# A change to a kernel

A Trainium2 kernel in raw Bass. Each change is traced through the code before it is run; then its result is given, and at the end why.

## The inputs

From the reference program:

~~~python
kernel_name = 'mk_cond_resid_d2_seqx_r2_c85c95'
~~~

The reference program's inputs, by name, type and shape:

~~~text
x: float32 [8, 512, 512]
cond_1024: float32 [8, 512]
L0_cond_base_layer: float32 [512, 512]
L0_cond_w1: float32 [512, 512]
L0_cond_b1: float32 [512]
L0_cond_w2: float32 [512, 8192]
L0_cond_b2: float32 [8192]
L0_cond_ln_g: float32 [512]
L0_cond_ln_b: float32 [512]
L1_cond_router_W: float32 [1024, 8]
L1_cond_router_bias: float32 [8]
L1_cond_w1: float32 [512, 1024]
L1_cond_w3: float32 [512, 1024]
L1_cond_w2: float32 [1024, 512]
L1_cond_W1e: float32 [8, 512, 512]
L1_cond_W2e: float32 [8, 512, 512]
~~~

## The kernel

This version passes the check below. Parts that the changes do not touch are left out, as marked.

~~~python
from contextlib import ExitStack
import concourse.bass as bass
from concourse import mybir
ALU = mybir.AluOpType
ACT = mybir.ActivationFunctionType
F32 = mybir.dt.float32
F32R = mybir.dt.float32r
I32 = mybir.dt.int32
U32 = mybir.dt.uint32
AX = mybir.AxisListType.X
ds = bass.ds
P = 128
TOPK = 2
LN_EPS = 1e-5
GATE_EPS = 1e-9
CH = 512
ROW, EROW, LAST = range(3)
COLS = 3
def build(nc, x, cond, base, cw1, cb1, cw2, cb2, ln_g, ln_b, rw, rb, w1, w3, w2, w1e, w2e, out):
    NB, T, D = x.shape
    KC = D // P
    TT = T // P
    HS = w1.shape[1]
    HC = HS // P
    E, _, HE = w1e.shape
    RK = cw2.shape[1] // (2 * D)
    N = NB * T
    NT = N // P
    GR = TT * P
# ... lines 30 to 32 left out
    PIECES = (2 * KC * HS + HC * D) // PIECE
    GROUPS_MAX = (N * TOPK + E * (GR - 1)) // GR
    SURE = N * TOPK // GR
    TAB = -(-(GROUPS_MAX + 1) // 8) * 8
    assert NB == 8 and T == D == HE == CH and TT == KC == 4 and E == 8 and HS == 1024 and RK == 8
    EARLY = 2
# ... lines 39 to 41 left out
    LOW, SCORES, STACK = 32, 64, 96
    KS = 72
    GB = 2
    GT = GB * TT
# ... lines 46 to 54 stand in the diff
    ys_d = nc.dram_tensor("ys_d", (GROUPS_MAX * GR, D), F32, kind="Internal").ap()
    x_view = x.rearrange("b (t p) d -> p (b t) d", p=P)
    x1_view = x1_d.rearrange("(n p) d -> p n d", p=P)
    out_view = out.rearrange("b (t p) d -> p (b t) d", p=P)
# ... lines 59 to 64 left out
    def row_bc(v, parts):
        return v.rearrange("(a n) -> a n", a=1).broadcast_to([parts, v.shape[0]])
    with ExitStack() as ctx:
        def sb(name, shape, dt=F32, where=ctx):
            return where.enter_context(nc.sbuf_tensor(name, shape, dt))
        def sem(name):
            return ctx.enter_context(nc.semaphore(name))
        M = [ctx.enter_context(nc.psum_tensor(f"M{i}", [P, CH], F32)) for i in range(4)]
        K = [ctx.enter_context(nc.psum_tensor(f"K{i}", [P, CH], F32)) for i in range(2)]
        L = ctx.enter_context(nc.psum_tensor("L", [P, CH], F32))
        Rb = ctx.enter_context(nc.psum_tensor("Rb", [P, CH], F32))
        U = K
        V = [L, Rb]
        G = K + V
# ... lines 79 to 82 left out
        WP, TP, SP_, XWP = M[2], M[3], L, Rb
        with ExitStack() as st:
            w2c = sb("w2c", [P, RING, KC, CC], F32, st)
            with ExitStack() as z:
# ... lines 87 to 94 left out
            XTB = sb("XTB", [P, KC, RK, 2, NB], F32, st)
        with ExitStack() as st:
# ... lines 97 to 99 left out
        with ExitStack() as st:
            sb("piece_hold", [P, KC * QC], F32, st)
            stkb = sb("stkb", [KS, D], F32R, st)
        with ExitStack() as st:
# ... lines 104 to 109 stand in the diff
            bh = sb("bh", [P, KC, D], F32R, st)
            bl = sb("bl", [P, KC, D], F32R, st)
            xtok = sb("xtok", [P, TT, D], F32, st)
            x1tok5 = sb("x1tok5", [P, TT, D], F32, st)
        w2h = sb("w2h", [P, HC, D], F32R)
        w2l = sb("w2l", [P, HC, D], F32R)
# ... lines 116 to 123 left out
        pos_all = sb("pos_all", [P, NT * TOPK])
        pos_int = sb("pos_int", [P, NT * TOPK], I32)
        ypos = sb("ypos", [P, NT * TOPK], I32)
        gate_all = sb("gate_all", [P, NT * TOPK])
        pos_fix = sb("pos_fix", [P, TT * TOPK], I32)
# ... lines 129 to 136 left out
        with ExitStack() as st:
# ... lines 138 to 143 left out
            msk = sb("msk", [P, GT, TOPK, E], F32, st)
            tk = sb("tk", [P, GT, TOPK, E], F32, st)
            sg = sb("sg", [P, GT * TOPK], F32, st)
            mkE = sb("mkE", [P, E, GT + 2], F32, st)
            pre = sb("pre", [P, E, GT + 2], F32, st)
            keep = sb("keep", [P, E, GT + 2], F32, st)
            at = sb("at", [P, E, GT + 1], F32, st)
        tw = sb("tw", [P, 12, E])
        twi = sb("twi", [P, 4, E], I32)
# ... lines 153 to 159 stand in the diff
        x1h = sb("x1h", [P, KC, T], F32R)
        x1l = sb("x1l", [P, KC, T], F32R)
        with ExitStack() as st:
            with ExitStack() as z:
                XW = sb("XW", [P, D], F32, z)
# ... lines 165 to 167 left out
            with ExitStack() as z:
# ... lines 169 to 172 left out
        with ExitStack() as st:
            hg = sb("hg", [P, 2, T], F32, st)
            yo = sb("yo", [P, TT, D], F32, st)
        slf = sb("slf", [P, 2, T])
        gTh = sb("gTh", [P, 2, T], F32R)
        gTl = sb("gTl", [P, 2, T], F32R)
# ... lines 179 to 207 left out
        with ExitStack() as st:
# ... lines 209 to 216 left out
            hTl = sb("hTl", [P, KC, GR], F32R, st)
            e2raw = sb("e2raw", [P, KC, D], F32, st)
        with ExitStack() as st:
            xres = sb("xres", [P, TT, D], F32, st)
# ... lines 221 to 228 stand in the diff
        w2c_in = [sem(f"w2c_in{i}") for i in range(RING)]
        wraw_in = [sem(f"wraw_in{i}") for i in range(2)]
        base_in = [sem(f"base_in{k}") for k in range(KC)]
        consts = sem("consts")
        waited = {e.engine: sem(f"waited_{n}") for n, e in
                  (("sp", nc.sync), ("pool", nc.gpsimd), ("dve", nc.vector), ("act", nc.scalar), ("pe", nc.tensor))}
# ... lines 235 to 250 left out
        xw_out = sem("xw_out")
# ... lines 252 to 258 left out
        sb_in = [sem(f"sb_in{i}") for i in range(2)]
# ... lines 260 to 294 left out
        pad_out = sem("pad_out")
        tabs = sem("tabs")
        dt_ = sem("dt")
        dy = sem("dy")
# ... lines 299 to 306 stand in the diff
                self.g_lo = sem(f"g_lo_{tag}")
# ... lines 308 to 313 stand in the diff
        xr_in = sem("xr_in")
        xt_f = sem("xt_f")
        xg_hi = sem("xg_hi")
        xg_lo = sem("xg_lo")
# ... lines 318 to 322 left out
        e2_lo = sem("e2_lo")
# ... lines 324 to 328 left out
        y_sb = sem("y_sb")
        y_out = [sem(f"y_out{i}") for i in range(2)]
        xq_in = sem("xq_in")
        xq_turned = sem("xq_turned")
        xres_in = sem("xres_in")
        xf_hi = sem("xf_hi")
        xf_lo = sem("xf_lo")
        pos_f = sem("pos_f")
        y_in = sem("y_in")
        gate_f = sem("gate_f")
        acc = sem("acc")
        comb = sem("comb")
# ... lines 341 to 357 left out
        K_USES = [("x", 0, 0), ("x", 0, 1), ("x", 0, 3)] + [("x", b, t) for b in range(1, NB) for t in range(TT)]
# ... lines 359 to 363 left out
        def k_free(eng, kind, b, t):
            n = K_AT[kind, b, t] - 2
            if n >= 0:
                was, wb, wt = K_USES[n]
# ... lines 368 to 379 left out
        def value(eng, col, at_, hi, lo=0):
            alone(eng)
            return eng.value_load(tab_i[0:1, ds(at_ * COLS + col, 1)], min_val=lo, max_val=hi)
        H_FREE, Y_FREE, YO_FREE = 2, KC, 16
        def groups(eng, body):
            last = value(eng, LAST, 0, GROUPS_MAX - 1, 1)
# ... lines 386 to 389 left out
        def alone(eng):
            eng.sem_inc(waited[eng.engine], 1)
        def acc_before(m):
            return m * (2 * TT) if isinstance(m, int) and m <= 1 else m * (2 * TT) - TT
        def first(b):
            return isinstance(b, int) and b == 0
# ... lines 396 to 408 left out
        def ffn_act(act, ffn, b, none, after={}, amid={}):
            for h in range(HC):
                n = b * HC + h
                act.wait_ge(ffn.u_ps, n + 1)
                if h >= 2 or not none:
                    act.wait_ge(ffn.g_lo, n - 1)
                nc.scalar.activation(slf[:, h % 2], U[h % 2][:], ACT.Silu).then_inc(ffn.silu, 1)
                if h in amid:
                    amid[h]()
                act.wait_ge(ffn.g_f, n + 1)
                before(act, ffn, b, h, none)
                nc.scalar.copy(gTh[:, h % 2], slf[:, h % 2]).then_inc(ffn.g_hi, 1)
                if h in after:
                    after[h]()
        def ffn_dve(dve, ffn, b, after={}, amid={}):
            for h in range(HC):
                n = b * HC + h
                dve.wait_ge(ffn.silu, n + 1)
                dve.wait_ge(ffn.v_ps, n + 1)
                nc.vector.tensor_tensor(slf[:, h % 2], V[h % 2][:], slf[:, h % 2], ALU.mult).then_inc(ffn.g_f, 1)
                if h in amid:
                    amid[h]()
                dve.wait_ge(ffn.g_hi, n + 1)
                nc.vector.tensor_tensor(gTl[:, h % 2], slf[:, h % 2], gTh[:, h % 2].bitcast(F32),
                                        ALU.subtract).then_inc(ffn.g_lo, 1)
                if h in after:
                    after[h]()
        def load_piece(sp, n):
# ... lines 437 to 439 left out
            if n % 3 < 2:
                src = (w1, w3)[n % 3].rearrange("(k p) c -> p k c", p=P)[:, :, n // 3 * QC:(n // 3 + 1) * QC]
# ... lines 442 to 446 left out
        def ranks(g):
            if g == NG - 1:
                return M[TT - 1][:, 0:(GT + 1) * E]
            at_ = 2 * GT * E + (g % 2) * (GT + 1) * E
            return Rb[:, at_:at_ + (GT + 1) * E]
# ... lines 452 to 457 stand in the diff
                sp.dma_start(dst, src).then_inc(small_in, 16)
            for t in range(TT):
                sp.dma_start(xtok[:, t], x_view[:, t, :]).then_inc(x_in[t], 16)
# ... lines 461 to 469 left out
            def load_x(b, t):
                home, landed, _ = x_home(b)
# ... lines 472 to 558 left out
            def load_rows(g):
                row = value(sp, ROW, g, E * REGION - GR)
                rows = xs_d[ds(row, GR), :].rearrange("(n t) (j f) -> j t n f", t=32, j=4)
# ... lines 562 to 587 left out
            last = value(sp, LAST, 0, GROUPS_MAX - 1, SURE - 1)
# ... lines 589 to 605 left out
            def load_quarters(b):
                alone(sp)
                rows = quarters(b + F0)
                for j in range(4):
                    sp.dma_start(xq[32 * j:32 * j + 32].rearrange("p t i f -> p (t i) f"), rows[j]).then_inc(xq_in, 16)
            load_quarters(0)
            store_y(last, 0)
            store_y(last, 1)
            sp.wait_ge(acc, TT)
            sp.wait_ge(x1_out[HELD], 32)
            sp.dma_start(xres[:], x1_view[:, HELD * TT:(HELD + 1) * TT, :]).then_inc(xres_in, 16)
            sp.wait_ge(xq_turned, TT)
            load_quarters(1)
            sp.wait_ge(comb, TT)
            sp.dma_start(out_view[:, KEPT * TT:(KEPT + 1) * TT, :], total[:]).then_inc(out_st, 16)
            sp.wait_ge(acc, acc_before(1) + TT)
            sp.dma_start(xres[:], x1_view[:, F0 * TT:(F0 + 1) * TT, :]).then_inc(xres_in, 16)
            sp.wait_ge(comb, 2 * TT)
            sp.dma_start(out_view[:, HELD * TT:(HELD + 1) * TT, :], total[:]).then_inc(out_st, 16)
            def fblock(b, ends):
                sp.wait_ge(acc, acc_before(b + 1) + TT)
# ... lines 627 to 633 stand in the diff
                sp.dma_start(out_view[:, ds(b * TT + (F0 - 1) * TT, TT), :], total[:]).then_inc(out_st, 16)
                for t in range(TT if ends else 0):
                    sp.wait_ge(comb, (b + 2) * TT + t + 1)
                    sp.dma_start(out_view[:, (b + F0) * TT + t:(b + F0) * TT + t + 1, :], total[:, t:t + 1]).then_inc(out_st, 16)
            with sp.Fori(1, NF - 1) as b:
                fblock(b, False)
            fblock(NF - 1, True)
            sp.wait_ge(out_st, 16 * (NB - 1 + TT))
        @block.gpsimd
        def _(pool):
            nc.gpsimd.memset(ident[:], 0.0).then_inc(consts, 1)
            nc.gpsimd.memset(ones[:], 1.0).then_inc(consts, 1)
            pool.wait_ge(consts, 2)
            nc.gpsimd.affine_select(out=ident[:], in_=ident[:], compare_op=ALU.not_equal, fill=1.0, base=0,
                                    pattern=[[-1, P]], channel_multiplier=1).then_inc(consts, 1)
            pool.wait_ge(base_lo, KC)
            nc.gpsimd.affine_select(out=upper[:], in_=ones[:], compare_op=ALU.is_gt, fill=0.0, base=0,
                                    pattern=[[1, P]], channel_multiplier=-1).then_inc(consts, 1)
            nc.gpsimd.iota(iota8[:], pattern=[[1, E]], base=0, channel_multiplier=0,
                           allow_small_or_imprecise_dtypes=True).then_inc(consts, 1)
# ... lines 654 to 673 left out
            def load_factors(home, blocks, landed):
                alone(pool)
                for rows, src in (((0, RK), xwh_rows), ((RK, 2 * RK), xwh_rows), ((2 * RK, 3 * RK), xwl_rows),
                                  ((LOW, LOW + RK), xwh_rows)):
                    pool.dma_start(home[rows[0]:rows[1]], src[1][:, blocks]).then_inc(landed, 16)
            pool.wait_ge(xw_hi, 1)
            alone(pool)
            pool.dma_start(xwh_d, XWh[:]).then_inc(xw_out, 16)
            pool.wait_ge(xw_lo, 1)
            alone(pool)
            pool.dma_start(xwl_d, XWl[:]).then_inc(xw_out, 16)
            pool.wait_ge(consts, 17)
            pool.wait_ge(xw_out, 32)
            load_factors(SB, slice(0, EARLY), sb_in[0])
            load_factors(SBx, slice(EARLY, NB), sb_in[1])
            for b in range(NB):
                pool.wait_ge(pos_rdy, b // GB + 1)
                x1_ready(pool, b)
                alone(pool)
                for t in range(TT):
                    for k in range(TOPK):
                        c = (b * TT + t) * TOPK + k
# ... lines 696 to 701 stand in the diff
            pool.wait_ge(ys_zero, 16 * (GROUPS_MAX - SURE))
            for s in range(2):
                pool.wait_ge(y_out[s], last * 16 + (16 + YO_FREE))
            pool.wait_ge(y_ps, last * TT + (TT + Y_FREE))
            alone(pool)
            def gather(b, m):
                nc.gpsimd.tensor_copy(pos_fix[:], ypos[:, ds(b * (TT * TOPK), TT * TOPK)]).then_inc(pos_f, 1)
                pool.wait_ge(pos_f, m + 1)
                if not (isinstance(m, int) and m == 0):
                    pool.wait_ge(comb, m * TT)
                alone(pool)
                for c in range(TT * TOPK):
# ... lines 714 to 716 left out
                    ).then_inc(y_in, 16)
                pool.wait_ge(y_in, (m + 1) * (16 * TT * TOPK))
            gather(KEPT, 0)
# ... lines 720 to 723 left out
        def _(act):
# ... lines 725 to 821 left out
            def cut_e1(g, m):
# ... lines 823 to 826 left out
                nc.scalar.copy(e1h[:, :, cols], e1raw[:, :, cols]).then_inc(e1_hi, 1)
            def cut_e2(g, m):
                act.wait_ge(e2_in, g * 16 + 16)
                act.wait_ge(y_ps, g * TT + Y_FREE)
                nc.scalar.copy(e2h[:, m], e2raw[:, m]).then_inc(e2_hi, 1)
            def cut_x(g, t):
                act.wait_ge(xt_f, g * TT + t + 1)
                if first(g):
                    act.wait_ge(S.v_ps, 2 * HC)
                else:
                    act.wait_ge(h_ps, g * KC)
                nc.scalar.copy(x1h[:, :, t * P:(t + 1) * P], xt[:, t % 2]).then_inc(xg_hi, 1)
            def gelu(g, m):
                act.wait_ge(h_ps, g * KC + m + 1)
                act.wait_ge(ht_lo, g * KC + (m - 1 + H_FREE))
                nc.scalar.activation(hg[:, m % 2], G[m][:], ACT.Gelu).then_inc(h_g, 1)
                act.wait_ge(h_g, g * KC + m + 1)
                act.wait_ge(y_ps, g * TT + Y_FREE)
                nc.scalar.copy(hTh[:, m], hg[:, m % 2]).then_inc(ht_hi, 1)
            def keep_y(g, t):
# ... lines 847 to 855 stand in the diff
            first_rows = {HC - 1: lambda: (cut_x(0, 0), cut_x(0, 1))}
            first_e1 = {2: lambda: (cut_e1(0, 0), cut_e1(0, 1)), 3: lambda: (cut_e1(0, 2), cut_e1(0, 3))}
            ffn_act(act, S, 1, False, first_e1, first_rows)
            act.sem_inc(y_sb, Y_FREE)
            cut_x(0, 2)
            cut_x(0, 3)
            act.wait_ge(S.g_lo, 2 * HC)
            nc.scalar.activation(gelu_on[:], iotap[:], ACT.Gelu).then_inc(a0, 1)
            def pass_group(g, n):
# ... lines 865 to 876 left out
                gelu(g, 3)
                if n is not None:
                    cut_e1(n, 3)
# ... lines 880 to 903 stand in the diff
                n[0] += 1
                ins.then_inc(dt_, 1)
                dve.wait_ge(dt_, n[0])
            tt, ts, red = nc.vector.tensor_tensor, nc.vector.tensor_scalar, nc.vector.tensor_reduce
            cnt, nt, ends, past, rows, t9 = (tw[:, i] for i in (0, 1, 2, 3, 4, 9))
            col = [tab[:, i:i + 1] for i in range(COLS)]
            tmp = [tw[:, 10, i:i + 1] for i in range(2)]
            link(nc.vector.scalar_tensor_tensor(out=cnt, in0=iota8[:], scalar=-float(REGION), in1=taken[:],
                                                op0=ALU.mult, op1=ALU.add))
            link(ts(twi[:, 0], cnt, float(GR - 1), None, ALU.add))
            link(ts(twi[:, 0], twi[:, 0], 9, None, ALU.logical_shift_right))
            link(nc.vector.tensor_copy(nt, twi[:, 0]))
            link(nc.vector.tensor_tensor_scan(ends, ones[:, 0:E], nt, 0.0, ALU.mult, ALU.add))
            link(ts(past, ends, iotap[:, 0:1], None, ALU.is_le))
            link(red(tmp[1], past, AX, ALU.add))
            link(ts(col[EROW], tmp[1], float(E - 1), float(KC), ALU.min, ALU.mult))
            link(ts(rows, nt, -float(GR), float(REGION), ALU.mult, ALU.add))
            link(tt(rows, rows, past, ALU.mult))
# ... lines 922 to 928 left out
        def rows_in_ys(dve):
            n = [0]
            def link(ins):
                n[0] += 1
                ins.then_inc(dy, 1)
                dve.wait_ge(dy, n[0])
            tt, ts = nc.vector.tensor_tensor, nc.vector.tensor_scalar
# ... lines 936 to 942 left out
        def gate_weights(dve):
            n = [0]
            def link(ins):
                n[0] += 1
                ins.then_inc(gates, 1)
                dve.wait_ge(gates, n[0])
            tt, ts = nc.vector.tensor_tensor, nc.vector.tensor_scalar
# ... lines 950 to 962 left out
        def _(dve):
            tt, ts = nc.vector.tensor_tensor, nc.vector.tensor_scalar
            n0 = [0]
            def link(ins):
                n0[0] += 1
                ins.then_inc(d0, 1)
                dve.wait_ge(d0, n0[0])
# ... lines 970 to 984 left out
            def st_lo(b):
                dve.wait_ge(s_hi, b + 1)
                rows = slice(LOW, LOW + RK)
# ... lines 988 to 1228 left out
            for t in range(TT):
                dve.wait_ge(S.sum_ps, t + 1)
                for j in range(4):
                    own = x1tok[i][:, t].rearrange("p (j c f) -> p j c f", j=4, c=KC)[:, j]
                    ins = nc.vector.scalar_tensor_tensor(
# ... lines 1234 to 1269 left out
            last = groups(dve, pass_group)
            def prepare(b, m):
                nc.vector.tensor_copy(gate_fix[:], gate_all[:, ds(b * (TT * TOPK), TT * TOPK)]).then_inc(gate_f, 1)
                dve.wait_ge(gate_f, m + 1)
                dve.wait_ge(xres_in, m * 16 + 16)
                if not first(m):
                    dve.wait_ge(out_st, m * 16)
            def fused(t, part, scale, n, done_):
                if n is not None:
                    dve.wait_ge(acc, n)
                    ins = nc.vector.scalar_tensor_tensor(out=total[:, t], in0=part, scalar=scale, in1=total[:, t],
                                                         op0=ALU.mult, op1=ALU.add)
                else:
                    for j in range(4):
                        ins = nc.vector.scalar_tensor_tensor(
# ... lines 1285 to 1287 left out
                            op0=ALU.mult, op1=ALU.add)
                ins.then_inc(done_, 1)
            def add_shared(t, of, n, done_):
                if isinstance(of, int) and of == 0:
                    dve.wait_ge(S.sum_ps, TT + t + 1)
                else:
                    dve.wait_ge(F.sum_ps, of * TT - 2 * TT + (t + 1))
                fused(t, M[t][:], 1.0 / 3, n, done_)
# ... lines 1296 to 1339 stand in the diff
        def _(pe):
            mm = nc.tensor.matmul
            def mm3(o, ah, al, bh_, bl_, start, stop):
                mm(o, ah, bh_, start=start, stop=False)
                mm(o, ah, bl_, start=False, stop=False)
                return mm(o, al, bh_, start=False, stop=stop)
            def turn8(dst, at_, src, k):
                return nc.tensor.transpose(dst[:, at_ + k * 8:at_ + (k + 1) * 8], src[:, k * P:(k + 1) * P], ident[0:8, 0:8])
            def xtr_part(b, t, c):
# ... lines 1349 to 1353 left out
                bank = k_bank("x", b, t)
                last_mm = nc.tensor.transpose(bank[:, c * P:(c + 1) * P], home[:, t, c * P:(c + 1) * P], ident[:])
                if c == KC - 1:
                    last_mm.then_inc(xt_ps, 1)
# ... lines 1358 to 1360 left out
            def base_half(b, t, half, between=lambda n: None):
# ... lines 1362 to 1374 left out
                rows = slice(t * P, (t + 1) * P)
                for i in range(2):
# ... lines 1377 to 1381 left out
                    last_mm = mm(bank[:], xh[:, c, rows], bl[:, c], start=False, stop=(c == KC - 1 and b < EARLY))
# ... lines 1383 to 1385 left out
            def pair(t, c, between=lambda n: None):
                xh, xl = xT[0]
                rows = slice(t * P, (t + 1) * P)
# ... lines 1389 to 1396 left out
                last_mm = mm(M[t][:], xh[:, c, rows], bl[:, c], start=False, stop=(c == KC - 1))
# ... lines 1398 to 1412 left out
            def scores(b):
# ... lines 1414 to 1420 left out
                for k in range(KC):
                    mm(s_bank(b)[0:STACK, :], SA[:, k, b], xh[:, k], start=(k == 0), stop=False)
                    last_mm = mm(s_bank(b)[0:STACK, :], SA[:, k, b], xl[:, k], start=False, stop=(k == KC - 1))
# ... lines 1424 to 1571 left out
            def ffn(S, b, xh, xl, banks, x_ready, sum_free, w13_ready=lambda h, i: None, w2_ready=lambda h: None, ups_first=False,
                    before_sums=lambda: None):
                def sums(h):
                    pe.wait_ge(S.g_lo, b * HC + h + 1)
                    w2_ready(h)
                    for t in range(TT):
                        if h == 0:
                            sum_free(t)
                        rows = slice(t * P, (t + 1) * P)
                        s_ = h % 2
                        last_mm = mm3(M[t][:], gTh[:, s_, rows], gTl[:, s_, rows], w2h[:, h], w2l[:, h], h == 0, h == HC - 1)
                        if h == HC - 1:
                            last_mm.then_inc(S.sum_ps, 1)
                    if h < HC - 1:
                        last_mm.then_inc(S.o_ps, 1)
                for h in range(HC):
                    n = b * HC + h
                    if h >= 2 or banks is None:
                        pe.wait_ge(S.silu, n - 1)
                        pe.wait_ge(S.g_f, n - 1)
                    part, cols = h * P // QC, slice(h * P % QC, h * P % QC + P)
                    for i, (bank, s_) in enumerate(((U[h % 2], S.u_ps), (V[h % 2], S.v_ps))):
                        w13_ready(h, i)
                        if h < 2 and banks is not None:
                            banks(h, i)
                        for k in range(KC):
                            if h == 0 and i == 0:
                                x_ready(k)
                            last_mm = mm3(bank[:], w13h[:, i, part, k, cols], w13l[:, i, part, k, cols], xh[:, k], xl[:, k],
                                          k == 0, k == KC - 1)
                        last_mm.then_inc(s_, 1)
                    if ups_first and h == HC - 2:
                        continue
                    if ups_first and h == HC - 1:
                        sums(HC - 3)
                    if h == 1:
                        before_sums()
                    if h > 0:
                        sums(h - 1)
                sums(HC - 1)
# ... lines 1612 to 1627 left out
            def mm1(g):
                pe.wait_ge(xg_lo, g * TT + TT)
                for m in range(KC):
# ... lines 1631 to 1633 left out
                    for k in range(KC):
                        last_mm = mm3(G[m][:], e1h[:, k, cols], e1l[:, k, cols], x1h[:, k], x1l[:, k], k == 0, k == KC - 1)
                    last_mm.then_inc(h_ps, 1)
            def mm2(g):
                for m in range(KC):
                    pe.wait_ge(ht_lo, g * KC + (m + 1 + H_FREE))
                    pe.wait_ge(e2_lo, g * KC + m + 1)
                    for t in range(TT):
                        if m == 0:
                            pe.wait_ge(h_g, g * KC + t + 1)
                        rows = slice(t * P, (t + 1) * P)
                        last_mm = mm3(G[t][:], hTh[:, m, rows], hTl[:, m, rows], e2h[:, m], e2l[:, m], m == 0, m == KC - 1)
                        if m == KC - 1:
                            last_mm.then_inc(y_ps, 1)
            pe.sem_inc(y_ps, Y_FREE)
            pe.wait_ge(tab_in, 16)
            pe.wait_ge(S.silu, 2 * HC)
            pe.wait_ge(S.g_f, 2 * HC)
            def pass_group(g, n):
# ... lines 1653 to 1667 stand in the diff
_OUTS = [((8, 512, 512), 'float32')]
def kernel(**inputs):
    import numpy as _np
    import concourse.bacc as _bacc
# ... lines 1672 to 1675 left out
    for name in _INS:
        a = _np.ascontiguousarray(inputs[name])
        arrays[f"in_{name}_dram"] = a
        args.append(nc.dram_tensor(f"in_{name}_dram", a.shape, _mybir.dt.from_np(a.dtype), kind="ExternalInput").ap())
    for i, (shape, dtype) in enumerate(_OUTS):
        dt = _mybir.dt.from_np(_np.dtype(dtype))
        args.append(nc.dram_tensor(f"out_{i}_dram", shape, dt, kind="ExternalOutput").ap())
# ... lines 1683 to 1686 left out
~~~

## The check

Each version is built for the chip and then run in the instruction-level simulator with its race detector on. The run must end, and the outputs must be finite and agree with the reference within bounds. A version can fail by a data race, a semaphore race, a deadlock, NaN or inf, wrong values, a read of memory that it has not written, or a refusal by the build. The simulator fills memory that was never written with NaN and refuses most reads of bytes that still belong to an earlier tile.

## Change 1, to the kernel above

~~~diff
--- before.py
+++ after.py
@@ -46,9 +46,15 @@
     NG = NB // GB
     NF = NB - 2
     HELD, KEPT = 0, 1
+    NP = 7
+    HT = T // 2
+    UP1_A, SUM_2, DIF_3, SUM_1, UP1_B, UP3_B, DIF_4, UP3_A = range(8)
+    STREAMED = (1, 2, 3, 5, 6, 7)
+    SPLIT = float(2 ** 12 + 1)
     F0 = 2
     xwh_d = nc.dram_tensor("xwh_d", (P, D), F32R, kind="Internal").ap()
     xwl_d = nc.dram_tensor("xwl_d", (P, D), F32R, kind="Internal").ap()
+    wide_d = nc.dram_tensor("wide_d", (len(STREAMED), P, 2 * NP * 2 * P), F32, kind="Internal").ap()
     x1_d = nc.dram_tensor("x1_d", (N, D), F32, kind="Internal").ap()
     xs_d = nc.dram_tensor("xs_d", (E * REGION, D), F32, kind="Internal").ap()
     tab_d = nc.dram_tensor("tab_d", (TAB, COLS), I32, kind="Internal").ap()
@@ -104,6 +110,15 @@
             sb("ring_hold", [P, 2 * KC * CC + KC * QC], F32, st)
             SBx = sb("SBx", [KS, NB - EARLY, D], F32R, st)
         xtok_b = w2c[:, 0, 2:4, :].rearrange("p k (u d) -> p (k u) d", u=2)
+        with ExitStack() as st:
+            wide = [sb(f"wide{i}", [P, 2, NP, 2, P], F32R, st) for i in range(4)]
+            parts = sb("parts", [P, 8, 2, P], F32, st)
+        with ExitStack() as st:
+            cuts = [sb(f"cuts{i}", [P, 2, NP, 2, P], F32, st) for i in range(4)]
+        with ExitStack() as st:
+            sb("wide_hold", [P, 4 * 2 * NP * 2 * P], F32, st)
+            xsum = sb("xsum", [P, 2, 2, HT], F32, st)
+            vv = sb("vv", [P, 2, T], F32, st)
         w13h = sb("w13h", [P, 2, HS // QC, KC, QC], F32R)
         w13l = sb("w13l", [P, 2, HS // QC, KC, QC], F32R)
         with ExitStack() as st:
@@ -153,7 +168,8 @@
         step = sb("step", [P, NT * TOPK])
         slots = sb("slots", [P, NT * TOPK])
         tab_i = sb("tab_i", [1, TAB * COLS], I32)
-        sb("route_hold", [P, 704])
+        xdif = sb("xdif", [P, 2, HT])
+        sb("route_hold", [P, 704 - 2 * HT])
         with ExitStack() as st:
             SA = sb("SA", [P, KC, NB, STACK], F32R, st)
             SB = sb("SB", [KS, 2, D], F32R, st)
@@ -221,8 +237,27 @@
             total = sb("total", [P, TT, D], F32, st)
             x1raw = sb("x1raw", [P, KC, TT, P], F32, st)
             xq = sb("xq", [P, TT, 4, P], F32, st)
-            sb("sum_hold", [P, 5, CH * 2], F32, st)
+            xmh, xml = [sb("xmh0", [P, 2, HT], F32R, st)], [sb("xml0", [P, 2, HT], F32R, st)]
+            wide.append(sb("wide4", [P, 2, NP, 2, P], F32R, st))
+            m1s = sb("m1s", [P, HT], F32, st)
+            sb("sum_hold", [P, HT], F32, st)
             yb = sb("yb", [P, TT * TOPK, D], F32, st)
+            for i in (1, 2):
+                xmh.append(sb(f"xmh{i}", [P, 2, HT], F32R, st))
+                xml.append(sb(f"xml{i}", [P, 2, HT], F32R, st))
+        def halves(v, c):
+            return v[:, c].rearrange("p (k n) -> p k n", k=2)
+        def raw(k, n):
+            return x1raw[:, 2 * k:2 * k + 2, 2 * n:2 * n + 2].rearrange("p k t n -> p k (t n)")
+        XM = [(halves(x1h, 0), halves(x1l, 0), raw(0, 0), 4), (halves(x1h, 1), halves(x1l, 1), xsum[:, 1], 6),
+              (xmh[0][:], xml[0][:], raw(0, 1), 7), (halves(x1h, 2), halves(x1l, 2), xsum[:, 0], 5),
+              (halves(x1h, 3), halves(x1l, 3), raw(1, 0), 4), (xmh[1][:], xml[1][:], xdif[:], 8),
+              (xmh[2][:], xml[2][:], raw(1, 1), 4)]
+        MADE, MIXES = 8, 7
+        def place(i):
+            return G[i // 2][:, i % 2 * HT:i % 2 * HT + HT]
+        def home_of(h):
+            return {0: 0, 4: 1, 1: 2, 5: 2, 2: 3, 6: 3, 3: 4, 7: 4}[h]
         small_in = sem("small_in")
         net_in = sem("net_in")
         late_in = sem("late_in")
@@ -299,8 +334,9 @@
         ys_zero = sem("ys_zero")
         class Ffn:
             def __init__(self, tag):
-                self.u_ps = sem(f"u_ps_{tag}")
-                self.v_ps = sem(f"v_ps_{tag}")
+                if tag == "s":
+                    self.u_ps = sem(f"u_ps_{tag}")
+                    self.v_ps = sem(f"v_ps_{tag}")
                 self.silu = sem(f"silu_{tag}")
                 self.g_f = sem(f"g_f_{tag}")
                 self.g_hi = sem(f"g_hi_{tag}")
@@ -308,6 +344,12 @@
                 self.o_ps = sem(f"o_ps_{tag}")
                 self.sum_ps = sem(f"sum_ps_{tag}")
         S, F = Ffn("s"), Ffn("f")
+        prod_ps = sem("prod_ps")
+        m1_sb = sem("m1_sb")
+        mixed = sem("mixed")
+        wide_in = [sem(f"wide_in{i}") for i in range(3)]
+        raw_in, RAW_0 = sb_in[1], 64
+        wide_out, WIDE_0 = xw_out, 32
         gates = sem("gates")
         tab_out = sem("tab_out")
         tab_in = sem("tab_in")
@@ -452,6 +494,7 @@
         CHOSEN_IN, RANK_IN = (2, 3, 5), (3, 4, 6)
         PIECE_AT = {(6, 1): 0, (7, 4): 1}
         PIECE_AFTER = {0: (3, 4), 1: (5, 6), 2: (7, 8), 3: (9,), 4: (10,), 5: (11,)}
+        WIDE_DONE = 17 + 8 * HC
         @block.sync
         def _(sp):
             for dst, src in ((craw[:], cond), (lng[:], row_bc(ln_g, 8)), (lnb[:], row_bc(ln_b, 8))):
@@ -627,7 +670,7 @@
                 alone(sp)
                 sp.dma_start(xres[:], x1_view[:, ds(b * TT + F0 * TT, TT), :]).then_inc(xres_in, 16)
                 if not ends:
-                    sp.wait_ge(xq_turned, b * TT + TT)
+                    sp.wait_ge(xq_turned, b * MADE + TT)
                     load_quarters(b + 1)
                 sp.wait_ge(comb, (b + 2) * TT)
                 alone(sp)
@@ -696,6 +739,38 @@
                         pool.indirect_dma_start(
                             out=xs_d, out_offset=bass.IndirectOffsetOnAxis(ap=pos_int[:, c:c + 1].bitcast(U32), axis=0),
                             in_=x1tok[b][:, t, :], in_offset=None).then_inc(scat[b], 16)
+            n_p = [17]
+            def link(ins):
+                n_p[0] += 1
+                ins.then_inc(consts, 1)
+                pool.wait_ge(consts, n_p[0])
+            pool.wait_ge(raw_in, RAW_0)
+            pool.wait_ge(S.v_ps, 2 * HC)
+            stored = {}
+            for i, h in enumerate((3, 5, 6, 7, 1, 2, 0, 4)):
+                alone(pool)
+                for at_, w, k in ((UP1_A, w1, 0), (UP1_B, w1, 1), (UP3_A, w3, 0), (UP3_B, w3, 1)):
+                    pool.dma_start(parts[:, at_], w.rearrange("(k p) c -> p k c", p=P)[:, 2 * k:2 * k + 2, h * P:(h + 1) * P]
+                                   ).then_inc(raw_in, 16)
+                pool.wait_ge(raw_in, RAW_0 + 64 * (i + 1))
+                for to, a, b, op in ((SUM_1, UP3_A, UP3_B, ALU.add), (SUM_2, SUM_1, UP1_A, ALU.subtract),
+                                     (DIF_3, UP1_A, UP3_A, ALU.subtract), (DIF_4, UP1_B, SUM_2, ALU.subtract)):
+                    link(nc.gpsimd.tensor_tensor(parts[:, to], parts[:, a], parts[:, b], op))
+                slot = {0: 0, 4: 1}.get(h, 2 + i % 2)
+                if slot in stored:
+                    pool.wait_ge(wide_out, WIDE_0 + 16 * stored[slot])
+                hi, lo, all_ = wide[slot][:, 0], wide[slot][:, 1], parts[:, 0:NP]
+                big, less = cuts[slot][:, 0], cuts[slot][:, 1]
+                link(nc.gpsimd.tensor_scalar(big, all_, SPLIT, None, ALU.mult))
+                link(nc.gpsimd.tensor_tensor(less, big, all_, ALU.subtract))
+                link(nc.gpsimd.tensor_tensor(hi, big, less, ALU.subtract))
+                link(nc.gpsimd.tensor_tensor(lo, all_, hi.bitcast(F32), ALU.subtract))
+                if h in STREAMED:
+                    alone(pool)
+                    pool.dma_start(wide_d[STREAMED.index(h)], wide[slot][:].rearrange("p a i k c -> p (a i k c)").bitcast(F32)
+                                   ).then_inc(wide_out, 16)
+                    stored[slot] = len(stored) + 1 if slot not in stored else max(stored.values()) + 1
+            assert n_p[0] == WIDE_DONE
             pool.wait_ge(tab_in, 16)
             last = value(pool, LAST, 0, GROUPS_MAX - 1, 1)
             pool.wait_ge(tabs, 3)
@@ -847,9 +922,12 @@
                 act.wait_ge(y_ps, g * TT + (t + 1 + Y_FREE))
                 act.wait_ge(y_out[t // 2], g * 16 + YO_FREE)
                 nc.scalar.copy(yo[:, t], G[t][:]).then_inc(y_sb, 1)
-            def cut_x1(b):
-                for c in range(KC):
-                    nc.scalar.copy(x1h[:, c], x1raw[:, c].rearrange("p t n -> p (t n)")).then_inc(xf_hi, 1)
+            def cut_x1(b, i, free=True):
+                hi, _, of, made = XM[i]
+                act.wait_ge(xq_turned, b * MADE + made)
+                if free:
+                    act.wait_ge(prod_ps, b * (NP * HC) + (i + 1 - NP))
+                nc.scalar.copy(hi, of).then_inc(xf_hi, 1)
             after = {h: lambda h=h: [cut_piece(n) for n in PIECE_AFTER[h]] for h in PIECE_AFTER}
             after[6] = cut_kept
             ffn_act(act, S, 0, True, after)
@@ -880,24 +958,57 @@
                     for t in range(TT):
                         cut_x(n, t)
                 else:
-                    act.wait_ge(xq_turned, TT)
                     act.wait_ge(h_ps, g * KC + KC)
-                    cut_x1(0)
+                    act.wait_ge(e2_lo, g * KC + KC)
+                    for i in range(NP):
+                        cut_x1(0, i, False)
                 for t in range(TT):
                     keep_y(g, t)
             last = groups(act, pass_group)
-            def fblock(b):
-                if first(b):
-                    for s in range(2):
-                        act.wait_ge(y_out[s], last * 16 + (16 + YO_FREE))
-                else:
-                    act.wait_ge(xq_turned, b * TT + TT)
-                    act.wait_ge(F.v_ps, b * HC)
-                    cut_x1(b)
-                ffn_act(act, F, b, first(b))
-            fblock(0)
-            with act.Fori(1, NF) as b:
-                fblock(b)
+            def load_wide(h):
+                alone(act)
+                act.dma_start(wide[home_of(h)][:].rearrange("p a i k c -> p (a i k c)").bitcast(F32), wide_d[STREAMED.index(h)]
+                              ).then_inc(wide_in[home_of(h) - 2], 16)
+            for s_ in range(2):
+                act.wait_ge(y_out[s_], last * 16 + (16 + YO_FREE))
+            act.wait_ge(wide_out, WIDE_0 + 16 * len(STREAMED))
+            load_wide(3)
+            def end_gate(b, h):
+                act.wait_ge(mixed, b * (MIXES * HC) + (MIXES * h + MIXES))
+                nc.scalar.activation(slf[:, h % 2], slf[:, h % 2], ACT.Silu).then_inc(F.silu, 1)
+            def split_gate(b, h):
+                act.wait_ge(F.g_f, b * HC + (h + 1))
+                if h >= 2:
+                    act.wait_ge(F.o_ps, b * (HC - 1) + (h - 1))
+                elif not first(b):
+                    act.wait_ge(*((F.o_ps, b * (HC - 1)) if h == 0 else (F.sum_ps, b * TT)))
+                nc.scalar.copy(gTh[:, h % 2], slf[:, h % 2]).then_inc(F.g_hi, 1)
+            def fblock(b, ends):
+                for h in range(HC):
+                    none = first(b) and h == 0
+                    was = (b, h - 1) if h > 0 else (b - 1, HC - 1)
+                    if not none:
+                        end_gate(*was)
+                        if was[1] in (1, 2, 3):
+                            load_wide(was[1] + 4)
+                        if was[1] in (5, 6, 7) and not (ends and h > 0):
+                            load_wide(was[1] - 4)
+                    act.wait_ge(prod_ps, b * (NP * HC) + (NP * h + 2))
+                    nc.scalar.copy(m1s[:], place(0)).then_inc(m1_sb, 1)
+                    if not none:
+                        split_gate(*was)
+                    if h == 0 and not first(b):
+                        for i in (5, 6):
+                            cut_x1(b, i)
+                    if h == HC - 1 and not ends:
+                        for i in range(5):
+                            cut_x1(b + 1, i)
+            fblock(0, False)
+            with act.Fori(1, NF - 1) as b:
+                fblock(b, False)
+            fblock(NF - 1, True)
+            end_gate(NF - 1, HC - 1)
+            split_gate(NF - 1, HC - 1)
         def tables(dve):
             n = [0]
             def link(ins):
@@ -1296,44 +1407,123 @@
             def add_expert(t, k, n, done_):
                 c = t * TOPK + k
                 fused(t, yb[:, c], gate_fix[:, c:c + 1], n, done_)
-            def start_sum(b, m):
-                prepare(b, m)
-                for t in range(TT):
+            def start_sum(m, ts_):
+                for t in ts_:
                     add_shared(t, m, None, acc)
-            def end_sum(m):
-                dve.wait_ge(y_in, m * (16 * TT * TOPK) + 16 * TT * TOPK)
-                for k in range(TOPK):
-                    for t in range(TT):
-                        add_expert(t, k, acc_before(m) + (k * TT + t + 1), acc if k == 0 else comb)
-            def whole_sum(b, m, ends):
-                prepare(b, m)
-                dve.wait_ge(y_in, (m + 1) * (16 * TT * TOPK))
-                for k in range(TOPK):
-                    for t in range(TT):
-                        add_expert(t, k, acc_before(m) + t + 1 if k > 0 else None, ends if k > 0 else acc)
-            def turn_block(b):
-                dve.wait_ge(xq_in, b * 64 + 64)
-                if not first(b):
-                    dve.wait_ge(xf_hi, b * KC)
-                for t in range(TT):
-                    nc.vector.transpose(x1raw[:, :, t].rearrange("p c (i n) -> p i c n", i=4),
-                                        xq[:, t].rearrange("p i (c f) -> p i c f", c=KC)).then_inc(xq_turned, 1)
-            def cut_block(b):
-                for c in range(KC):
-                    dve.wait_ge(xf_hi, b * KC + c + 1)
-                    tt(x1l[:, c], x1raw[:, c].rearrange("p t n -> p (t n)"), x1h[:, c].bitcast(F32),
-                       ALU.subtract).then_inc(xf_lo, 1)
-            turn_block(0)
-            cut_block(0)
-            start_sum(KEPT, 0)
-            ffn_dve(dve, F, 0, {2: lambda: end_sum(0), 3: lambda: turn_block(1), 5: lambda: whole_sum(HELD, 1, comb)})
-            cut_block(1)
-            start_sum(F0, 2)
+            def end_sum(m, n):
+                if isinstance(n, int) and n == 0:
+                    dve.wait_ge(y_in, m * (16 * TT * TOPK) + 16 * TT * TOPK)
+                k, t = divmod(n, TT)
+                add_expert(t, k, acc_before(m) + (k * TT + t + 1), acc if k == 0 else comb)
+            def whole_sum(b, m, n, ends):
+                k, t = divmod(n, TT)
+                if n == 0:
+                    prepare(b, m)
+                    dve.wait_ge(y_in, (m + 1) * (16 * TT * TOPK))
+                add_expert(t, k, acc_before(m) + t + 1 if k > 0 else None, ends if k > 0 else acc)
+            def turn_tile(b, t):
+                if t == 0:
+                    dve.wait_ge(xq_in, b * 64 + 64)
+                    if not first(b):
+                        dve.wait_ge(xf_hi, b * NP)
+                nc.vector.transpose(x1raw[:, :, t].rearrange("p c (i n) -> p i c n", i=4),
+                                    xq[:, t].rearrange("p i (c f) -> p i c f", c=KC)).then_inc(xq_turned, 1)
+            def mix_x(b, i):
+                dve.wait_ge(xq_turned, b * MADE + (TT + i))
+                to, a, c = ((xsum[:, 0], raw(0, 1), raw(0, 0)), (xsum[:, 1], raw(1, 1), xsum[:, 0]),
+                            (raw(0, 1), raw(1, 1), raw(0, 1)), (xdif[:], raw(1, 0), xsum[:, 1]))[i]
+                tt(to, a, c, ALU.subtract).then_inc(xq_turned, 1)
+            def cut_x1(b, i):
+                hi, lo, of, _ = XM[i]
+                dve.wait_ge(xf_hi, b * NP + (i + 1))
+                tt(lo, of, hi.bitcast(F32), ALU.subtract).then_inc(xf_lo, 1)
+            def mix(b, h, i, to, other):
+                dve.wait_ge(prod_ps, b * (NP * HC) + (NP * h + min(i // 2 * 2 + 2, NP)))
+                tt(to, place(i), other, ALU.add).then_inc(mixed, 1)
+            def end_gate(b, h):
+                mix(b, h, 6, slf[:, h % 2, HT:T], slf[:, h % 2, HT:T])
+            def by_silu(b, h):
+                dve.wait_ge(F.silu, b * HC + (h + 1))
+                tt(slf[:, h % 2], vv[:, h % 2], slf[:, h % 2], ALU.mult).then_inc(F.g_f, 1)
+            def fblock(b, work):
+                for h in range(HC):
+                    none = first(b) and h == 0
+                    was = (b, h - 1) if h > 0 else (b - 1, HC - 1)
+                    s1, s2 = slf[:, h % 2, 0:HT], slf[:, h % 2, HT:T]
+                    v1, v2 = vv[:, h % 2, 0:HT], vv[:, h % 2, HT:T]
+                    todo = work.get(h, {})
+                    if not none:
+                        end_gate(*was)
+                    todo.get("first", lambda: None)()
+                    if not none:
+                        by_silu(*was)
+                    todo.get("second", lambda: None)()
+                    if not none:
+                        split_gate(*was)
+                    dve.wait_ge(m1_sb, b * HC + (h + 1))
+                    mix(b, h, 1, s2, m1s[:])
+                    dve.wait_ge(mixed, b * (MIXES * HC) + (MIXES * h + 1))
+                    mix(b, h, 2, v1, s2)
+                    dve.wait_ge(mixed, b * (MIXES * HC) + (MIXES * h + 2))
+                    mix(b, h, 3, v2, v1)
+                    mix(b, h, 3, s2, s2)
+                    todo.get("third", lambda: None)()
+                    mix(b, h, 4, s1, m1s[:])
+                    dve.wait_ge(mixed, b * (MIXES * HC) + (MIXES * h + 3))
+                    mix(b, h, 5, v1, v1)
+                    todo.get("last", lambda: None)()
+            def split_gate(b, h):
+                dve.wait_ge(F.g_hi, b * HC + (h + 1))
+                tt(gTl[:, h % 2], slf[:, h % 2], gTh[:, h % 2].bitcast(F32), ALU.subtract).then_inc(F.g_lo, 1)
+            def all_of(*calls):
+                def run():
+                    for f, *a in calls:
+                        f(*a)
+                return run
+            for t in range(TT):
+                turn_tile(0, t)
+            dve.wait_ge(consts, WIDE_DONE)
+            for i in range(4):
+                mix_x(0, i)
+            for i in range(NP):
+                cut_x1(0, i)
+            prepare(KEPT, 0)
+            start_sum(0, range(TT))
+            ends_0 = [(end_sum, 0, n) for n in range(2 * TT)]
+            held = [(whole_sum, HELD, 1, n, comb) for n in range(2 * TT)]
+            turns_1 = [(turn_tile, 1, t) for t in range(TT)]
+            mix_1 = [(mix_x, 1, i) for i in range(4)]
+            fblock(0, {2: {"third": all_of(*ends_0[0:2]), "last": all_of(*ends_0[2:4])},
+                       3: {"third": all_of(*ends_0[4:6]), "last": all_of(*ends_0[6:8])},
+                       4: {"third": all_of(*turns_1[0:2]), "last": all_of(*turns_1[2:4])},
+                       5: {"third": all_of(*mix_1[0:2]), "last": all_of(*mix_1[2:4])},
+                       6: {"third": all_of(*held[0:2]), "last": all_of(*held[2:8])},
+                       7: {"third": all_of((cut_x1, 1, 0), (cut_x1, 1, 1)), "last": all_of((cut_x1, 1, 2), (cut_x1, 1, 3))}})
+            def head(b):
+                return {0: {"first": all_of((cut_x1, b, 4)), "third": all_of((cut_x1, b, 5)),
+                            "last": all_of((cut_x1, b, 6), (prepare, b + (F0 - 1), b + 1), (start_sum, b + 1, (0, 1)))},
+                        1: {"second": all_of((start_sum, b + 1, (2,))), "third": all_of((start_sum, b + 1, (3,)))}}
             with dve.Fori(1, NF - 1) as b:
-                ffn_dve(dve, F, b, {2: lambda: end_sum(b + 1), 4: lambda: turn_block(b + 1)})
-                cut_block(b + 1)
-                start_sum(b + F0, b + 2)
-            ffn_dve(dve, F, NF - 1, {2: lambda: end_sum(NF), HC - 3: lambda: whole_sum(NF - 1 + F0, NF + 1, acc)})
+                ends = [(end_sum, b + 1, n) for n in range(2 * TT)]
+                fblock(b, {**head(b),
+                           **{h: {"third": all_of((turn_tile, b + 1, h - 2)), "last": all_of(*ends[2 * h - 4:2 * h - 2])}
+                              for h in range(2, 6)},
+                           6: {"third": all_of((mix_x, b + 1, 0), (mix_x, b + 1, 1)),
+                               "last": all_of((mix_x, b + 1, 2), (mix_x, b + 1, 3))},
+                           7: {"third": all_of((cut_x1, b + 1, 0), (cut_x1, b + 1, 1)),
+                               "last": all_of((cut_x1, b + 1, 2), (cut_x1, b + 1, 3))}})
+            ends = [(end_sum, NF, n) for n in range(2 * TT)]
+            whole = [(whole_sum, NF - 1 + F0, NF + 1, n, acc) for n in range(2 * TT)]
+            fblock(NF - 1, {**head(NF - 1),
+                            2: {"third": all_of(*ends[0:2]), "last": all_of(*ends[2:4])},
+                            3: {"third": all_of(*ends[4:6]), "last": all_of(*ends[6:8])},
+                            6: {"third": all_of(*whole[0:2]), "last": all_of(*whole[2:4])},
+                            7: {"third": all_of(*whole[4:6])}})
+            end_gate(NF - 1, HC - 1)
+            by_silu(NF - 1, HC - 1)
+            split_gate(NF - 1, HC - 1)
+            for f, *a in whole[6:8]:
+                f(*a)
             for t in range(TT):
                 add_shared(t, NF + 1, acc_before(NF + 1) + (TT + t + 1), comb)
         @block.tensor
@@ -1653,15 +1843,52 @@
                 mm1(g)
                 mm2(g)
             last = groups(pe, pass_group)
-            def banks_f(h, i):
-                t = G.index((U, V)[i][h])
-                pe.wait_ge(y_sb, last * TT + (t + 1 + Y_FREE))
-            def fblock(b):
-                ffn(F, b, x1h, x1l, banks_f if first(b) else None, lambda k: pe.wait_ge(xf_lo, b * KC + k + 1),
-                    lambda t: pe.wait_ge(acc, t + 1 if first(b) else acc_before(b + 1) + (t + 1)))
-            fblock(0)
-            with pe.Fori(1, NF) as b:
-                fblock(b)
+            def down(b, h, ts_):
+                pe.wait_ge(F.g_lo, b * HC + (h + 1))
+                for t in ts_:
+                    if h == 0:
+                        pe.wait_ge(acc, t + 1 if first(b) else acc_before(b + 1) + (t + 1))
+                    rows, s_ = slice(t * P, (t + 1) * P), h % 2
+                    last_mm = mm3(M[t][:], gTh[:, s_, rows], gTl[:, s_, rows], w2h[:, h], w2l[:, h], h == 0, h == HC - 1)
+                    if h == HC - 1:
+                        last_mm.then_inc(F.sum_ps, 1)
+                    elif t == TT - 1:
+                        last_mm.then_inc(F.o_ps, 1)
+            def free(b, h, bank):
+                if first(b) and h == 0:
+                    pe.wait_ge(y_sb, last * TT + (bank + 1 + Y_FREE))
+                else:
+                    pe.wait_ge(mixed, b * (MIXES * HC) + (MIXES * (h - 1) + (1, 4, 6, 7)[bank]))
+            def product(b, h, i):
+                if h == 0:
+                    pe.wait_ge(xf_lo, b * NP + (i + 1))
+                if i % 2 == 0:
+                    free(b, h, i // 2)
+                hi, lo, w = *XM[i][0:2], wide[home_of(h)]
+                for k in range(2):
+                    last_mm = mm3(place(i), w[:, 0, i, k], w[:, 1, i, k], hi[:, k], lo[:, k], k == 0, k == 1)
+                last_mm.then_inc(prod_ps, 1)
+            def wide_ready(b, h):
+                if home_of(h) < 2:
+                    return
+                j, n = home_of(h) - 2, (0 if h < 4 else 1) + (1 if home_of(h) == 4 else 0)
+                if not (first(b) and n == 0):
+                    pe.wait_ge(wide_in[j], b * 32 + 16 * n)
+            def fblock(b, ends):
+                for h in range(HC):
+                    none = first(b) and h == 0
+                    was = (b, h - 1) if h > 0 else (b - 1, HC - 1)
+                    wide_ready(b, h)
+                    for i in range(NP):
+                        product(b, h, i)
+                        if not none and i >= NP - 2:
+                            down(*was, (0, 1) if i == NP - 2 else (2, 3))
+            pe.wait_ge(consts, WIDE_DONE)
+            fblock(0, False)
+            with pe.Fori(1, NF - 1) as b:
+                fblock(b, False)
+            fblock(NF - 1, True)
+            down(NF - 1, HC - 1, range(TT))
 _INS = ['x', 'cond_1024', 'L0_cond_base_layer', 'L0_cond_w1', 'L0_cond_b1', 'L0_cond_w2', 'L0_cond_b2', 'L0_cond_ln_g',
         'L0_cond_ln_b', 'L1_cond_router_W', 'L1_cond_router_bias', 'L1_cond_w1', 'L1_cond_w3', 'L1_cond_w2',
         'L1_cond_W1e', 'L1_cond_W2e']
~~~

### Trace

1. Hunks in order.
- Constants, `wide_d` (6 × 128 × 3584 fp32, DRAM).
- `wide[0..3]` and `parts`, with `cuts`, `xsum` and `vv` laid over the same bytes, ahead of `w13h`/`w13l`.
- `xdif` cut out of `route_hold`.
- `xmh0`/`xml0`, `wide4`, `m1s` in place of part of `sum_hold`; `XM`, `place`, `home_of`.
- `Ffn("f")` loses `u_ps`/`v_ps`. New semaphores are `prod_ps`, `m1_sb`, `mixed`, `wide_in[3]`; `raw_in` is `sb_in[1]` from 64, `wide_out` is `xw_out` from 32.
- SP: the `xq_turned` stride becomes 8.
- Pool: builds eight weight sets, storing six to DRAM.
- ACT, DVE, PE: the last FFN becomes seven half-width products per `h`, mixed on DVE.

2. Overlay sizes. One `wide` tile is 2·7·2·128·4 = 14336 bytes, four make 57344, and `parts` is 8192, giving 65536. `xsum` and `vv` are 4096 each, exactly the bytes of `parts`. With HS = 1024, `w13h` and `w13l` take 2·4·1024·4 = 32768 each, also 65536. In the last area, 2048 + 2048 + 14336 + 1024 + 1024 = 20480 = 5·1024·4, so `yb` stays in place. `xdif` takes 2048 of the 2816 bytes of `route_hold`. The sizes close.

3. May Pool overwrite `w13h`/`w13l`? `pool.wait_ge(S.v_ps, 2 * HC)` is 16, the last shared up-product. TensorE matmuls complete in program order, as the Trainium skill's tensor-engine page states, so the last reads are finished.

4. Pool arithmetic. Four loads per set raise `raw_in` by 64, and the wait is 64 + 64(i+1), the full count of all loads issued. Each of the eight ops goes through `link`, so 17 + 64 = 81 = `WIDE_DONE`. `cuts` and `wide` share addresses: `hi` replaces `big`, `lo` replaces `less`, element on element, with waits between. All are in SBUF, legal for GpSimd. The next loads into `parts` follow the finished `lo` op. This part closes.

5. Pool stores, by hand. The order of `h` is 3, 5, 6, 7, 1, 2, 0, 4.
- i=0, h=3, slot 2: no wait, store A, `stored[2] = 1`.
- i=1, h=5, slot 3: not in `stored`, so no wait; store B, `stored[3] = 2`.
- i=2, h=6, slot 2: `pool.wait_ge(wide_out, WIDE_0 + 16 * stored[slot])` is 48. Then `big` is written over slot 2, which store A reads.
- i=3, h=7, slot 3: waits 64 with A, B, C issued.
- i=4 waits 80 and i=5 waits 96, each with one later store issued.

Question: does 48 mean that store A is complete? Both A and B add 16 to `wide_out`, and both have been issued before the wait.

6. What orders A before B? Between them stand `alone(pool)`, a sequencer increment, four loads and their `raw_in` wait, and compute links. The load wait counts loads, not A. Nothing waits for A before B is issued. The Trainium skill's DMA page says that the ring does not order completions and warns specifically that two DMAs in flight on one semaphore can let the earlier one's wait pass on the later one's increments; it asks for a semaphore per in-flight slot. So 48 may be reached by a mix of A's and B's increments while part of A still reads slot 2. The wait can be met by different increments, and the write of `big` behind it is then unordered with A. The neighbouring code uses one semaphore per slot (`wide_in`, `y_out`, `wraw_in`), while `wide_out` is one counter for two slots. This is a finding.

7. Stored contents and homes. Slot 2 ends with h=1 and slot 3 with h=2, the homes of `home_of`; 0 and 4 have their own. ACT waits `WIDE_0 + 96`, the full total, before reading `wide_d`. Home 2: h=1 needs 0, h=5 needs 16, block 1's h=1 needs 32. Home 4: 16, 32, then 48. `load_wide` follows `end_gate`, whose `mixed` count 7h+7 implies all seven products are done. The last block skips reloads after 5 and 6 but still loads h=3 at its h=0. This closes, each home having one load in flight.

8. PSUM banks. `place(i)` uses halves of G[0..3]. DVE waits for both halves (`min(i//2*2+2, NP)`). ACT reads `place(0)` after two products, and DVE reads `place(1)` after `m1_sb`, so those reads do not meet. PE reuses banks at `mixed` 1, 4, 6, 7, each after that bank's last mix. The second half's `start` clears the bank's bits, but the first half's group is finished and its data stay.

9. x cuts. At h=7 ACT cuts five pieces of the next block, waiting on 56(b+1)+i−6; for i=4 that is product 4 of h=7, with pieces 5 and 6 cut at the next h=0. PE's products 0 to 4 do not need those cuts, so no cycle forms. `turn_tile` waits 7b for `x1raw`. The counts close.

10. DVE mixing, h=0. Increments: s2 (1), v1 (2), v2 (3), s2 in place (4), s1 (5), v1 in place (6), s2 from `place(6)` (7). Explicit waits are for 1, 2 and 3. Does anything wait for 4 before `end_gate` reads s2? Its wait is `prod_ps`; PE's product 6 waits at the first block's `h` = 0 only for `y_sb` and an earlier `xf_lo`, and from `h` = 1 on for the previous `h`'s `mixed`. So at the first block's `h` = 0 the s2 read-after-write has no semaphore. The vector-engine page says DVE's drain does not make such a read safe in general, though one intervening op removed the measured staleness, and here two stand between. `fused` waits on `acc` even for a write four ops back. This is a second suspicion, possible as a data race, and it comes only in the last FFN.

11. `by_silu` reads v1/v2 after `F.silu`, which ACT raises after `mixed` 7; `gTh` reuse waits on `F.o_ps` or `F.sum_ps`. Both close.

12. Weighing. The bookkeeping of homes, banks and products closes. The Pool stores come first in time: the wait at 48 with A and B outstanding on one counter is met on every schedule and does not identify its producer. The missing wait for `mixed` 4 comes later and is less certain. The forecast is a semaphore race on `wide_out` (`xw_out`).

Verdict before the run: it fails with a semaphore race (chance of passing: 24 in 100).

### Result

The version failed with a data race.

~~~text
RaceCondition: Single-core race (core 0)
READ(slf) without proper synchronization with prior op WRITE(slf) which is DVE instruction #718, but this READ is only synchronized with DVE instructions through #717.
Prior Instruction I-3215 : DVE TensorTensor wait:S[prod_ps]>=4 out=[dt.float32@slf_set+256:[[1024, 128], [1, 256]]] in=[dt.float32@K1_set+256:[[512, 128], [1, 256]], dt.float32@slf_set+256:[[1024, 128], [1, 256]]] op=AluOpType.add  update:S[mixed]++1
Current Instruction I-3222 : DVE TensorTensor wait:S[prod_ps]>=7 out=[dt.float32@slf_set+256:[[1024, 128], [1, 256]]] in=[dt.float32@Rb_set:[[512, 128], [1, 256]], dt.float32@slf_set+256:[[1024, 128], [1, 256]]] op=AluOpType.add  update:S[mixed]++1
~~~

## Trying a fix

Step 10 named this fault: I-3215 is `mix(b, h, 3, s2, s2)`, DVE #718, raising `mixed` to 7h+4; I-3222 is `end_gate` reading `slf` with only `prod_ps` >= 7, while DVE's last count, 7h+3, reaches #717. `end_gate` must wait for 7h+4.

~~~diff
--- before.py
+++ after.py
@@ -1442,4 +1442,5 @@
                 tt(to, place(i), other, ALU.add).then_inc(mixed, 1)
             def end_gate(b, h):
+                dve.wait_ge(mixed, b * (MIXES * HC) + (MIXES * h + 4))
                 mix(b, h, 6, slf[:, h % 2, HT:T], slf[:, h % 2, HT:T])
             def by_silu(b, h):
~~~

The wait counts the in-place write of `s2`, and `end_gate` is the one path to product 6, including the final call. Increments 4 to 6 are issued earlier on DVE itself, so no cycle arises; the uncounted 5 and 6 follow 4 on that engine, as 4 and 5 follow the existing wait for 3. The other in-place mix, on `v1`, is covered. The shared `wide_out` counter of step 6 remains the chief doubt. Chance of passing: 77 in 100.

The patched version passed the check.

The run confirms that this wait closes the reported pair and that no second fault showed in the simulator; the patched version was not run on a chip. The patch cures the fault: it adds only the missing DVE order, for all rounds, and gives up no part of the change. The doubt about `wide_out` did not come true, with those lines unpatched. No other printed mix lacks such a wait. One clause before the run is wrong: increments 4 and 5 are issued before the existing wait for 3, not after it. They are safe there because both come after increment 3 on DVE, as 5 and 6 come after 4 at the new wait.

## Why change 1 failed

By the checker's rule, program order on DVE does not make a read after a write safe; a wait or an explicit drain has to cover the last write. The vector-engine page likewise says that the drain between DVE ops does not make such a read safe. Before the change, `ffn_dve` had that cover: its reads of `slf` followed waits on `silu` or `g_hi`. Harm on a chip is unclear: one intervening op removed the staleness that the page measured, which is no guarantee.

The trace in hindsight. Step 10 found the pair, the missing wait and the two ops between. Step 12 then ranked it below step 6 as "less certain", although no semaphore ordered the read on any schedule; a chip measurement was allowed to soften the checker's rule.

The false conclusion is step 6's, that 48 may be reached "while part of A still reads slot 2". "The load wait counts loads, not A" overlooks what a full load count implies. Set i = 1 issues its four loads after store A, and Pool waits for all of them before it issues B.

The DMA page that step 6 uses says that a Pool-issued DMA posts its increment from all 16 engines, each as a strongly ordered write that lands only after that engine's earlier writes, across its queues. So A's increments precede B's, and B's cannot stand in for them at 48. Step 6's "Nothing waits for A before B is issued" is false in effect, and step 12's claim that the wait at 48 is met with A and B outstanding and "does not identify its producer" falls with it. The patched version leaves the `wide_out` lines as they were, and it passed.

To carry over. When DVE writes a value, in place or not, and DVE reads it again later, find the semaphore wait or the explicit drain that covers the last write, and do not discount its absence because other DVE ops intervene. Before calling a shared DMA counter racy, check whether a wait between the two DMAs already orders them, as the full wait on SWDGE loads issued after store A does here before store B.
